# A change to a kernel

A Trainium2 kernel in raw Bass. Each change is traced through the code before it is run; then its result is given, and at the end why.

## The inputs

The reference program's inputs, by name, type and shape:

~~~text
L0_attn_x: float32 [1, 4096, 256]
L0_attn_in_ln_w: float32 [256]
L0_attn_in_ln_b: float32 [256]
L0_attn_q_ln_w: float32 [256]
L0_attn_q_ln_b: float32 [256]
L0_attn_k_ln_w: float32 [256]
L0_attn_k_ln_b: float32 [256]
L0_attn_out_ln_w: float32 [256]
L0_attn_out_ln_b: float32 [256]
L0_attn_W_in: float32 [256, 1024]
L0_attn_W_out: float32 [512, 256]
L0_attn_Wq: float32 [256, 512]
L0_attn_bq: float32 [512]
L0_attn_Wk: float32 [256, 512]
L0_attn_bk: float32 [512]
L0_attn_smear_factor: float32 [16]
L0_attn_log_scale: float32 [16]
L0_ffn_wqkv: float32 [2, 256, 1536]
L0_ffn_q_scale: float32 [2, 64]
L0_ffn_k_scale: float32 [2, 64]
L0_ffn_wo: float32 [2, 512, 256]
L0_ffn_ln_g: float32 [2, 256]
L0_ffn_ln_b: float32 [2, 256]
L0_ffn_w1: float32 [2, 256, 1364]
L0_ffn_b1: float32 [2, 1364]
L0_ffn_w2: float32 [2, 682, 256]
L0_ffn_b2: float32 [2, 256]
~~~

## The kernel

This version passes the check below. Parts that the changes do not touch are left out, as marked.

~~~python
from contextlib import ExitStack
import numpy as np
import concourse.bass as bass
from concourse import mybir
F32 = mybir.dt.float32
F32R = mybir.dt.float32r
ALU = mybir.AluOpType
ACT = mybir.ActivationFunctionType
AX_X = mybir.AxisListType.X
P = 128
D = 256
DC = D // P
TOKENS = 4096
NW = TOKENS // P
LAYERS = 2
IN_ROWS = 6 * DC
NORM_ROWS = 10 * DC
UNITS = LAYERS * NW
EPS = 1e-5
MH, MD = 16, 32
ME = MH * MD
MG = ME // P
MR = P // MD
MV = MD + 1
H, HD = 8, 64
E = H * HD
HP = H // 2
QK_SCALE = 8.0
HID = int(D * 4 * 2 / 3)
HC = -(-HID // P)
HIDP = HC * P
TAIL = HID - (HC - 1) * P
ROWS = NORM_ROWS + LAYERS * 2 * HC
MASKED = 1e30
SHIFTS = ((0, 112), (112, P - 1))
STEP_HEADS = {"a0": (0, 2), "a1": (1, 3), "b0": (4, 6), "b1": (5, 7)}
# ... lines 37 to 56 left out
    before = np.where(i >= j, f(0), f(MASKED)).astype(f)
# ... lines 58 to 64 left out
    at, n = {}, 0
    for name, a in parts.items():
        at[name] = (n, n + a.shape[1])
# ... lines 68 to 80 left out
    def __init__(self, k, c, low):
        self.k, self.c, self.low = k, c, low
        self.parity = c % 2
    def number(self):
        return 2 * self.k + self.c
    def back(self, d):
        return Unit(self.k, self.c - d, self.low - d)
    def exists(self):
        return self.low >= 0
    def turn(self):
        return self.k + self.c // 2
class Steps:
    def __init__(self, sem, names):
        self.sem, self.names, self.next = sem, names.split(), 0
    def done(self, name):
        assert self.names[self.next] == name, (self.names[self.next], name)
        self.next = (self.next + 1) % len(self.names)
        return self.sem
    def at(self, name, unit):
        return len(self.names) * unit.number() + self.names.index(name) + 1
def build(nc, x_d, in_w, in_b, q_w, q_b, k_w, k_b, out_w, out_b, W_in, W_out, Wq, bq, Wk, bk,
          smear, log_scale, wqkv, q_scale, k_scale, wo, ln_g, ln_b, w1, b1, w2, b2,
          table_d, rot_d, table_at, out_d):
    TW = table_d.shape[1]
    x2_d = nc.dram_tensor("x2_between_layers", [TOKENS, D], F32, kind="Internal").ap()
    s_d = nc.dram_tensor("s_between_passes", [TOKENS, D], F32, kind="Internal").ap()
    x_f = x_d.rearrange("a t d -> (a t) d")
    out_f = out_d.rearrange("a t d -> (a t) d")
    with ExitStack() as ctx:
        def sb(name, shape):
            return ctx.enter_context(nc.sbuf_tensor(name, shape, F32))
        def sb_halves(name, shape):
            with nc.sbuf_tensor(name + "_in", shape, F32) as loaded:
                pass
            return sb(name, shape), loaded
        def sem(name):
            return ctx.enter_context(nc.semaphore(name))
        table = sb("table", [P, TW])
        def tab(name):
            a, b = table_at[name]
            return table[:, a:b]
# ... lines 122 to 149 left out
        zero_col = sb("zero_col", [P, 1])
        paced = sb("paced", [P, 1 + len(STEP_HEADS)])
        x_s = sb("x_s", [P, 2, D])
        xn = sb("xn", [P, 2, D])
# ... lines 154 to 189 left out
        xT = sb("xT", [P, 2, DC, P + 1])
# ... lines 191 to 222 left out
        bank = [ctx.enter_context(nc.psum_tensor(f"bank{i}", [P, 512], F32)) for i in range(8)]
        mix_bank = bank[0:2]
        proj_bank = bank[2]
# ... lines 226 to 234 left out
        norm_dve = Steps(sem("norm_dve"), "stat aggr var xn sq var2 xh")
        norm_pool = Steps(sem("norm_pool"), "rstd rstd2")
        proj_pe = Steps(sem("proj_pe"), "xt q k v qt kt")
        proj_act = Steps(sem("proj_act"), "halo xt q k square v qt kt")
        proj_dve = Steps(sem("proj_dve"), "xl sqsum clip cos rot knorm ql kl")
# ... lines 240 to 251 left out
        x_loaded = [sem(f"x_loaded{i}") for i in range(2)]
# ... lines 253 to 278 left out
        ROWS_DMAS = 6
        MLP_ROWS_DMAS = 4 + 4 * LAYERS
        SMALL_DMAS = 4 + 2 * LAYERS + 2
        MIX_W_DMAS = 3
        PADS = 3
        W1_DMAS = 2
        W2_DMAS = 2
        QKV_CUT = {0: 0, NW: 1}
        WO_CUT = {1: 0, NW + 1: 1}
        W1_FOLD = {1: 0, NW + 2: 1}
        POOL_SETUP = 6
        ONCE = Unit(0, 0, 0)
        block = ctx.enter_context(nc.Block())
        row = lambda u: bass.ds(u.number() * P, P)
        window = lambda u: u if u.low < NW else u.back(NW)
        layer = lambda u: 0 if u.low < NW else 1
        def halved(ap):
            return ap.bitcast(F32R)
        def iterations(eng, body):
            edge = 4
            for first, last in ((0, NW), (NW, UNITS)):
                for i in range(first, first + edge):
                    body(Unit(i // 2, i % 2, i))
                low = first + edge
                with eng.Fori(low // 2, last // 2 - 1) as k:
                    body(Unit(k, 0, low))
                    body(Unit(k, 1, low))
                for i in range(last - 2, last):
                    body(Unit(i // 2, i % 2, i))
            for i in range(UNITS, UNITS + 3):
                body(Unit(i // 2, i % 2, i))
        def turn_bank(u, a):
            return proj_bank if u.low < NW else mix_bank[a]
        def norm_cols(n):
            return cols[:, n * DC:(n + 1) * DC]
        def streams(i):
            return (i if i.low < NW else None,
                    i if i.low < UNITS else None,
                    i.back(1) if 1 <= i.low < UNITS + 1 else None,
                    i.back(2) if 2 <= i.low < UNITS + 2 else None,
                    i.back(3) if i.low >= NW + 3 else None)
# ... lines 320 to 329 left out
            def everywhere(v):
                return v.unsqueeze(0).to_broadcast([P, v.shape[0]])
            def load_wqkv(l):
                sp.dma_start(wqkv_in[:, 1, :, :], wqkv[l].rearrange("(c p) n -> p c n", p=P)).then_inc(wqkv_loaded, 16)
            def load_wo(l):
                sp.dma_start(wo_in[:, 1, :, :], wo[l].rearrange("(c p) n -> p c n", p=P)).then_inc(wo_loaded, 16)
            def load_w1(l):
                w1_v = w1[l].rearrange("(c p) (a n) -> p c a n", p=P, a=2)
                w1_t = w1_s[:, :, :].rearrange("p c (a n) -> p c a n", a=2)
                for a in range(2):
                    sp.dma_start(w1_t[:, :, a, 0:HID], w1_v[:, :, a, :]).then_inc(w1_loaded, 16)
            def load_w2(l):
                sp.dma_start(w2_s[:, 0:HC - 1, :],
                             w2[l][0:(HC - 1) * P, :].rearrange("(m p) n -> p m n", p=P)).then_inc(w2_loaded, 16)
                sp.dma_start(w2_s[0:TAIL, HC - 1, :], w2[l][(HC - 1) * P:HID, :]).then_inc(w2_loaded, 16)
            def load_b2(l):
                sp.dma_start(b2_s[:, :], everywhere(b2[l])).then_inc(b2_loaded, 16)
# ... lines 347 to 384 left out
                        sp.wait_ge(norm_dve.sem, norm_dve.at("xn", n.back(2)))
# ... lines 386 to 391 left out
                        sp.wait_ge(proj_pe.sem, proj_pe.at("xt", n.back(2)))
                    else:
                        sp.wait_ge(norm_dve.sem, norm_dve.at("xn", n.back(2)))
# ... lines 395 to 462 left out
        def _(pool):
# ... lines 464 to 474 left out
            def root(out, in_, w):
                return pool.tensor_tensor(out, in_, half_neg[:, 0:w], ALU.pow)
            def body(i):
# ... lines 478 to 484 left out
                if proj is not None:
# ... lines 486 to 492 left out
                    pool.tensor_tensor(rot_t[:, :, :, :],
                                       rot_s[:, p, :, :].unsqueeze(2).to_broadcast([P, 4, 2, HD // 2]),
                                       rot_scale[layer(u)][:, :, :, :], ALU.mult).then_inc(proj_pool.done("table"), 1)
                if proj is not None:
                    u = proj
                    pool.wait_ge(proj_act.sem, proj_act.at("k", u))
                    pool.wait_ge(proj_pool.sem, proj_pool.at("table", u))
                    r5 = raw[:, :].rearrange("p (a h s f) -> p a h s f", a=2, h=H, s=2)
# ... lines 501 to 513 left out
                if proj is not None:
                    u, p = proj, proj.parity
                    pool.wait_ge(proj_dve.sem, proj_dve.at("clip", u))
                    root(inv_norm[:, p, :], sq_clip[:, :], 2 * H).then_inc(proj_pool.done("inv"), 1)
                if mix is not None:
# ... lines 519 to 544 left out
                if att_u is not None:
                    if window(att_u).low == 0:
                        pool.wait_ge(b2_loaded, 16 * (layer(att_u) + 1))
                    pool.wait_ge(att_dve.sem, att_dve.at("x1", att_u))
                    pool.tensor_tensor(x1b[:, att_u.parity, :], x1[:, att_u.parity, :], b2_s[:, :],
# ... lines 550 to 569 left out
            def norm1(n):
                pool.wait_ge(norm_dve.sem, norm_dve.at("var", n))
                root(small_x[:, 1:2], small_x[:, 0:1], 1).then_inc(norm_pool.done("rstd"), 1)
            def norm2(n):
                pool.wait_ge(norm_dve.sem, norm_dve.at("var2", n))
                root(small_x[:, 3:4], small_x[:, 2:3], 1).then_inc(norm_pool.done("rstd2"), 1)
            iterations(pool, body)
        @block.scalar
        def _(act):
            def copy(out, in_):
                return act.activation(out, in_, ACT.Copy)
            act.wait_ge(mix_w_loaded, 16 * MIX_W_DMAS)
# ... lines 582 to 591 left out
            def cut_qkv(l, name, cols):
                act.wait_ge(wqkv_loaded, 16 * (l + 1))
                copy(halved(wqkv_s[:, 0, :, cols]), wqkv_in[:, 1, :, cols]).then_inc(setup_act.done(f"{name}_{l}"), 1)
            def cut_wo(l):
                act.wait_ge(wo_loaded, 16 * (l + 1))
                copy(halved(wo_s[:, 0, :, :]), wo_in[:, 1, :, :]).then_inc(setup_act.done(f"wo_{l}"), 1)
            def exps(step, a):
                s = list(STEP_HEADS).index(step)
                act.wait_ge(att_dve.sem, att_dve.at("s" + step, a))
                for j, h in enumerate(STEP_HEADS[step]):
                    c = 2 * s + j
                    ins = act.activation(prob[:, h, :], prob[:, h, :], ACT.Exp, bias=row_min[:, c:c + 1],
                                         scale=-1.0, accum_out=row_sum[:, c:c + 1])
                ins.then_inc(att_act.done("e" + step), 1)
            def turned(step, half, a, b):
                act.wait_ge(att_pe.sem, att_pe.at("t" + step, a))
                copy(pT[:, half, :, :], b[:, :].rearrange("p (b i) -> p b i", b=4))\
                    .then_inc(att_act.done("t" + step), 1)
            def last_gates(m):
                bias = b1_s[layer(m)]
                act.wait_ge(mlp_pe.sem, mlp_pe.at("ga", m))
                for j in range(4, HC):
                    ins = act.activation(gel[:, j, :], mlp_bank[0][:, (j - 4) * P:(j - 3) * P], ACT.Gelu,
                                         bias=bias[:, HC + j:HC + j + 1])
                ins.then_inc(mlp_act.done("ga"), 1)
            def body(i):
                mix, proj, a, m, f = streams(i)
                if i.low in QKV_CUT:
                    cut_qkv(QKV_CUT[i.low], "q", slice(0, E))
                if proj is not None:
                    act.wait_ge(proj_pe.sem, proj_pe.at("xt", proj))
                    if proj.back(1).exists():
                        act.wait_ge(proj_dve.sem, proj_dve.at("xl", proj.back(1)))
                    if window(proj).low > 0:
                        copy(halved(xT[:, :, 1, 0:1]), halved(xT[:, :, 1, P:P + 1])).then_inc(proj_act.done("halo"), 1)
                    else:
                        copy(halved(xT[:, :, 1, 0:1]), zero_col[:, :].unsqueeze(1).to_broadcast([P, 2, 1]))\
                            .then_inc(proj_act.done("halo"), 1)
                    act.wait_ge(proj_act.sem, proj_act.at("halo", proj))
                    copy(halved(xT[:, 0, :, 1:P + 1]), proj_bank[:, 0:D].rearrange("p (c t) -> p c t", c=DC))\
                        .then_inc(proj_act.done("xt"), 1)
                if mix is not None:
                    act.wait_ge(mix_pe.sem, mix_pe.at("xt", mix))
                    copy(halved(xhT[:, 0, :, :]), mix_bank[0][:, 0:D].rearrange("p (c t) -> p c t", c=DC))\
                        .then_inc(mix_act.done("xt"), 1)
                if i.low in QKV_CUT:
                    cut_qkv(QKV_CUT[i.low], "kv", slice(E, 3 * E))
                if f is not None:
                    act.wait_ge(mlp_dve.sem, mlp_dve.at("x2", f))
                    act.activation(y_tanh, x2[:, :], ACT.Tanh, scale=0.5).then_inc(fin_act.done("tanh"), 1)
                if a is not None:
                    exps("a0", a)
                if proj is not None:
                    act.wait_ge(proj_pe.sem, proj_pe.at("q", proj))
                    copy(raw[:, 0:E], proj_bank[:, :]).then_inc(proj_act.done("q"), 1)
                if a is not None:
                    exps("a1", a)
                    exps("b0", a)
                if proj is not None:
                    act.wait_ge(proj_pe.sem, proj_pe.at("k", proj))
                    copy(raw[:, E:2 * E], proj_bank[:, :]).then_inc(proj_act.done("k"), 1)
                if m is not None:
                    act.wait_ge(mlp_pe.sem, mlp_pe.at("ht", m))
                    copy(hT_n[:, :, :], mlp_bank[1][:, 0:D].rearrange("p (c t) -> p c t", c=DC))\
                        .then_inc(mlp_act.done("ht"), 1)
                if proj is not None:
                    act.wait_ge(proj_act.sem, proj_act.at("k", proj))
                    act.activation(rot[:, :], raw[:, :], ACT.Square).then_inc(proj_act.done("square"), 1)
                if a is not None:
                    for k in range(2):
# ... lines 662 to 672 left out
                if m is not None:
                    bias = b1_s[layer(m)]
                    if f is not None:
                        act.wait_ge(fin_dve.sem, fin_dve.at("u", window(f)))
                    act.wait_ge(mlp_pe.sem, mlp_pe.at("g0", m))
                    for j in range(4):
# ... lines 679 to 702 left out
                if proj is not None:
                    act.wait_ge(proj_pe.sem, proj_pe.at("v", proj))
                    if a is not None:
                        act.wait_ge(att_pe.sem, att_pe.at("pvb", a))
                    copy(v_loc[:, proj.parity, :], proj_bank[:, :]).then_inc(proj_act.done("v"), 1)
                if proj is not None:
                    act.wait_ge(proj_pe.sem, proj_pe.at("qt", proj))
                    copy(halved(qT[:, 0, :, :]), turn_bank(proj, 0)[:, :].rearrange("p (g i) -> p g i", g=HP))\
                        .then_inc(proj_act.done("qt"), 1)
                if m is not None and mix is not None:
                    last_gates(m)
                if mix is not None:
                    act.wait_ge(mix_pe.sem, mix_pe.at("gt", mix))
                    copy(goT, mix_bank[0][:, :].rearrange("p (g i) -> p g i", g=MG))\
                        .then_inc(mix_act.done("gt"), 1)
                if proj is not None:
                    act.wait_ge(proj_pe.sem, proj_pe.at("kt", proj))
                    if window(proj).low == 0:
                        copy(halved(kT[:, :, :, 1 - proj.parity, :]),
                             zero_col[:, :].unsqueeze(1).unsqueeze(2).to_broadcast([P, 2, HP, P]))
                    copy(halved(kT[:, 0, :, proj.parity, :]), turn_bank(proj, 1)[:, :].rearrange("p (g i) -> p g i", g=HP))\
                        .then_inc(proj_act.done("kt"), 1)
            iterations(act, body)
        @block.vector
        def _(dve):
            spread = rot_other[:, 0:3 * DC * P].rearrange("p (n c t) -> p n c t", n=3, c=DC)
            def pace(at=0):
                dve.memset(paced[:, at:at + 1], 0.0)
            def norm1(n):
                p = n.parity
                dve.wait_ge(x_loaded[p], 16 * (n.turn() + 1))
                dve.bn_stats(stats_x[:, :], x_s[:, p, :]).then_inc(norm_dve.done("stat"), 1)
                dve.wait_ge(norm_dve.sem, norm_dve.at("stat", n))
                pace()
                dve.bn_aggr(mv_x[:, :], stats_x[:, :]).then_inc(norm_dve.done("aggr"), 1)
                dve.wait_ge(norm_dve.sem, norm_dve.at("aggr", n))
                dve.tensor_scalar(small_x[:, 0:1], mv_x[:, 1:2], EPS, None, ALU.add)\
                   .then_inc(norm_dve.done("var"), 1)
            def norm2(n):
                p = n.parity
                dve.wait_ge(norm_pool.sem, norm_pool.at("rstd", n))
                if n.back(2).exists():
                    dve.wait_ge(att_dve.sem, att_dve.at("x1", n.back(2)))
                dve.tensor_scalar(xn[:, p, :], x_s[:, p, :], mv_x[:, 0:1], small_x[:, 1:2],
                                  ALU.subtract, ALU.mult).then_inc(norm_dve.done("xn"), 1)
                dve.tensor_scalar(small_x[:, 2:3], mv_x[:, 1:2], small_x[:, 1:2], small_x[:, 1:2],
                                  ALU.mult, ALU.mult).then_inc(norm_dve.done("sq"), 1)
                dve.wait_ge(norm_dve.sem, norm_dve.at("sq", n))
                dve.tensor_scalar(small_x[:, 2:3], small_x[:, 2:3], EPS, None, ALU.add)\
                   .then_inc(norm_dve.done("var2"), 1)
            def norm3(n):
                p = n.parity
                dve.wait_ge(norm_pool.sem, norm_pool.at("rstd2", n))
                if n.back(1).exists():
                    dve.wait_ge(mix_pe.sem, mix_pe.at("xt", n.back(1)))
                dve.tensor_scalar(xh[:, :], xn[:, p, :], small_x[:, 3:4], None, ALU.mult)\
                   .then_inc(norm_dve.done("xh"), 1)
            def scores(step, a, b):
                s = list(STEP_HEADS).index(step)
                at = (2 if window(a).low == 0 else a.parity) * P
                mask = masks[:, at:at + 2 * P]
                dve.wait_ge(att_pe.sem, att_pe.at("s" + step, a))
                pace(1 + s)
                for j, h in enumerate(STEP_HEADS[step]):
                    c = 2 * s + j
                    ins = dve.tensor_tensor_reduce(prob[:, h, :], b[:, j * 2 * P:(j + 1) * 2 * P], mask,
                                                   inv_norm[:, a.parity, h:h + 1], 3e38, ALU.add, ALU.min,
                                                   row_min[:, c:c + 1])
                ins.then_inc(att_dve.done("s" + step), 1)
            def weigh(step, a):
                s = list(STEP_HEADS).index(step)
                dve.wait_ge(att_act.sem, att_act.at("e" + step, a))
                dve.reciprocal(row_inv[:, 2 * s:2 * s + 2], row_sum[:, 2 * s:2 * s + 2])\
                   .then_inc(att_dve.done("r" + step), 1)
                dve.wait_ge(att_dve.sem, att_dve.at("r" + step, a))
                for j, h in enumerate(STEP_HEADS[step]):
                    c = 2 * s + j
                    ins = dve.tensor_scalar(prob[:, h, :], prob[:, h, :], row_inv[:, c:c + 1], None, ALU.mult)
                ins.then_inc(att_dve.done("n" + step), 1)
            def heads(ap):
                return ap.rearrange("p (h d) -> p h d", d=MD)
# ... lines 784 to 800 left out
            def state_add(mix, g):
                k = str(g // 2)
                b = mix_bank[g // 2][:, 0:2 * MR * MV].rearrange("p (g c) -> p g c", g=2)
                dve.wait_ge(mix_pe.sem, mix_pe.at("st" + k, mix))
                dve.wait_ge(mix_pool.sem, mix_pool.at("sdec", mix))
                for r in range(MR):
                    rows, cols = slice(r * MD, (r + 1) * MD), slice(r * MV, (r + 1) * MV)
                    ins = dve.tensor_tensor(state[rows, g:g + 2, cols], b[rows, :, cols],
                                            state[rows, g:g + 2, cols], ALU.add)
                ins.then_inc(mix_dve.done("st" + k), 1)
            def decay_scores(mix, r):
                b = mix_bank[r % 2][:, :].rearrange("p (g i) -> p g i", g=MG)
                dve.wait_ge(mix_pe.sem, mix_pe.at(f"s{r}", mix))
                dve.tensor_tensor(att[:, r, 0:MG // 2, :], b[:, 0:MG // 2, :], decay[:, r, :, :], ALU.mult)
                dve.tensor_tensor(att[:, r, MG // 2:MG, :], b[:, MG // 2:MG, :],
                                  causal.unsqueeze(1).to_broadcast([P, MG // 2, P]), ALU.mult)\
                   .then_inc(mix_dve.done(f"s{r}"), 1)
            def hidden_tail(m):
                bias = b1_s[layer(m)]
                dve.wait_ge(mlp_act.sem, mlp_act.at("ga", m))
                for j in range(4, HC):
                    ins = dve.scalar_tensor_tensor(hid[:, j, :], mlp_bank[0][:, (j - 2) * P:(j - 1) * P],
                                                   bias[:, j:j + 1], gel[:, j, :], ALU.add, ALU.mult)
                ins.then_inc(mlp_dve.done("ga"), 1)
            def first_norm():
                norm1(Unit(0, 0, 0))
                norm2(Unit(0, 0, 0))
                norm3(Unit(0, 0, 0))
# ... lines 829 to 840 left out
            def low(w, w_in, c, scale):
                return dve.scalar_tensor_tensor(halved(w[:, 1, c, :]), w_in[:, 1, c, :], norm_cols(scale)[:, c:c + 1],
                                                w[:, 0, c, :], ALU.mult, ALU.subtract)
# ... lines 844 to 883 left out
            def cut_qkv(l, name, cols):
                dve.wait_ge(setup_act.sem, setup_act.at(f"{name}_{l}", ONCE))
                dve.tensor_tensor(halved(wqkv_s[:, 1, :, cols]), wqkv_in[:, 1, :, cols], wqkv_s[:, 0, :, cols],
                                  ALU.subtract).then_inc(setup_dve.done(f"{name}_{l}"), 1)
            def cut_wo(l):
                dve.wait_ge(setup_act.sem, setup_act.at(f"wo_{l}", ONCE))
                dve.tensor_tensor(halved(wo_s[:, 1, :, :]), wo_in[:, 1, :, :], wo_s[:, 0, :, :], ALU.subtract)\
                   .then_inc(setup_dve.done(f"wo_{l}"), 1)
            def low_out(a, first, name, steps):
                dve.wait_ge(att_act.sem, att_act.at(name, a))
                dve.tensor_tensor(halved(oT[:, 1, first:first + 2, :]),
                                  att_bank[1][:, 0:2 * P].rearrange("p (b i) -> p b i", b=2),
                                  oT[:, 0, first:first + 2, :], ALU.subtract).then_inc(att_dve.done(steps), 1)
            def low_turned(u, name, done, halves, b):
                dve.wait_ge(proj_act.sem, proj_act.at(name, u))
                dve.tensor_tensor(halved(halves[:, 1]), b[:, :].rearrange("p (g i) -> p g i", g=HP), halves[:, 0],
                                  ALU.subtract).then_inc(proj_dve.done(done), 1)
            def low_x(xt, b):
                return dve.tensor_tensor(halved(xt[:, 1, :, :]), b[:, 0:D].rearrange("p (c t) -> p c t", c=DC),
                                         xt[:, 0, :, :], ALU.subtract)
            def fold(l):
                at = NORM_ROWS + l * 2 * HC
                dve.wait_ge(setup_pe.sem, setup_pe.at(f"b1_{l}", ONCE))
                dve.tensor_tensor(b1_s[l][:, :], proj_bank[:, 0:2 * HC], cols[:, at:at + 2 * HC], ALU.add)\
                   .then_inc(setup_dve.done(f"b1_{l}"), 1)
                for c in range(DC):
                    ins = dve.tensor_scalar(w1_s[:, c, :], w1_s[:, c, :], norm_cols(6 + 2 * l)[:, c:c + 1],
                                            None, ALU.mult)
                ins.then_inc(setup_dve.done(f"w1_{l}"), 1)
            def body(i):
                mix, u, a, m, f = streams(i)
                nxt = i.back(-1) if i.low + 1 < NW else None
                if i.low in QKV_CUT:
                    cut_qkv(QKV_CUT[i.low], "q", slice(0, E))
                if i.low in W1_FOLD:
                    fold(W1_FOLD[i.low])
                if u is not None:
                    dve.wait_ge(proj_act.sem, proj_act.at("xt", u))
                    low_x(xT[:, :, :, 1:P + 1], proj_bank).then_inc(proj_dve.done("xl"), 1)
                if mix is not None:
                    dve.wait_ge(mix_act.sem, mix_act.at("xt", mix))
                    low_x(xhT, mix_bank[0]).then_inc(mix_dve.done("xl"), 1)
                if i.low in QKV_CUT:
                    cut_qkv(QKV_CUT[i.low], "kv", slice(E, 3 * E))
                if 1 <= i.low <= NW:
                    y = i.back(1)
                    dve.wait_ge(mix_pool.sem, mix_pool.at("yrstd", y))
                    dve.tensor_scalar(y_n[:, :], mix_bank[1][:, 0:D], mv_y[:, 0:1], small_y[:, 1:2], ALU.subtract, ALU.mult)\
# ... lines 932 to 934 left out
                if m is not None:
                    dve.wait_ge(shifted[m.parity], 48 * (m.turn() + 1))
                    dve.bn_stats(stats_h[:, 0:6], x1[:, m.parity, 0:P])
                    dve.bn_stats(stats_h[:, 6:12], x1_shift[:, m.parity, :]).then_inc(mlp_dve.done("stat"), 1)
# ... lines 939 to 985 left out
                if u is not None:
                    dve.wait_ge(proj_act.sem, proj_act.at("square", u))
                    dve.tensor_reduce(sq_sum[:, :], rot[:, :].rearrange("p (h d) -> p h d", d=HD), AX_X, ALU.add)\
                       .then_inc(proj_dve.done("sqsum"), 1)
                    dve.wait_ge(proj_dve.sem, proj_dve.at("sqsum", u))
                    dve.tensor_scalar(sq_clip[:, :], sq_sum[:, :], 1e-24, None, ALU.max)\
                       .then_inc(proj_dve.done("clip"), 1)
                if a is not None and mix is not None:
                    scores("b1", a, att_bank[0])
# ... lines 995 to 1015 left out
                if u is not None:
                    four = lambda ap: ap.rearrange("p (a h d) -> p a h d", a=2, h=H)
                    dve.wait_ge(proj_pool.sem, proj_pool.at("table", u))
                    dve.tensor_tensor(four(rot[:, :]), four(raw[:, :]),
                                      rot_t[:, 0:2, :, :].rearrange("p a s f -> p a (s f)").unsqueeze(2)
                                      .to_broadcast([P, 2, H, HD]), ALU.mult).then_inc(proj_dve.done("cos"), 1)
                if a is not None:
                    low_out(a, 0, "pva", "la")
                if u is not None:
                    dve.wait_ge(proj_pool.sem, proj_pool.at("other", u))
                    dve.wait_ge(proj_dve.sem, proj_dve.at("cos", u))
                    dve.tensor_tensor(rot[:, :], rot[:, :], rot_other[:, :], ALU.add)\
                       .then_inc(proj_dve.done("rot"), 1)
                if i.low in WO_CUT:
                    cut_wo(WO_CUT[i.low])
# ... lines 1031 to 1035 left out
                if u is not None:
                    k_h = rot[:, E:2 * E].rearrange("p (h d) -> p h d", d=HD)
                    dve.wait_ge(proj_pool.sem, proj_pool.at("inv", u))
                    dve.wait_ge(proj_dve.sem, proj_dve.at("rot", u))
                    dve.tensor_tensor(k_h, k_h, inv_norm[:, u.parity, H:2 * H].unsqueeze(2).to_broadcast([P, H, HD]),
                                      ALU.mult).then_inc(proj_dve.done("knorm"), 1)
                if m is not None:
                    bias = b1_s[layer(m)]
# ... lines 1044 to 1070 left out
                if a is not None:
# ... lines 1072 to 1074 left out
                    else:
                        res = x_res
                        dve.wait_ge(res_loaded[a.parity], 16 * (window(a).turn() + 1))
                    dve.tensor_tensor(x1[:, a.parity, :], att_bank[2][:, 0:D], res[:, a.parity, :], ALU.add)\
                       .then_inc(att_dve.done("x1"), 1)
# ... lines 1080 to 1084 left out
                    mix_read(mix, 2)
                if mix is not None:
                    state_add(mix, 0)
                if nxt is not None:
                    norm3(nxt)
                if mix is not None:
                    state_add(mix, 2)
                if u is not None and mix is not None:
                    low_turned(u, "kt", "kl", kT[:, :, :, u.parity, :], turn_bank(u, 1))
                if m is not None:
                    dve.wait_ge(mlp_pe.sem, mlp_pe.at("w2", m))
                    dve.wait_ge(att_pool.sem, att_pool.at("x1b", m))
                    if layer(m) == 1:
                        dve.wait_ge(x2_stored, 16 * NW)
                    elif m.back(1).exists():
                        dve.wait_ge(x2_stored, 16 * m.number())
                    dve.tensor_tensor(x2[:, :], mlp_bank[1][:, 0:D], x1b[:, m.parity, :], ALU.add)\
                       .then_inc(mlp_dve.done("x2"), 1)
                if mix is not None:
# ... lines 1104 to 1114 left out
        def _(pe):
            def mm(out, lhsT, rhs, first, last):
                return pe.matmul(out, lhsT, rhs, start=first, stop=last)
            def mm3(out, left, right, first, last):
                for n, (a, b) in enumerate(((1, 0), (0, 1), (0, 0))):
                    ins = pe.matmul(out, halved(left[:, a]), halved(right[:, b]), start=first and n == 0,
                                    stop=last and n == 2)
                return ins
            def transposes(out, parts):
                for j, part in enumerate(parts):
                    ins = pe.transpose(out[:, j * P:(j + 1) * P], part, ident)
                return ins
# ... lines 1127 to 1144 left out
            pe.wait_ge(setup_dve.sem, setup_dve.at("bias", ONCE))
            pe.wait_ge(setup_pool, POOL_SETUP)
            def proj_bank_free(u):
                if u.low <= NW:
                    pe.wait_ge(proj_dve.sem, proj_dve.at("kl", u.back(1)))
                else:
                    pe.wait_ge(proj_act.sem, proj_act.at("v", u.back(1)))
            def fold(i, l):
                pe.wait_ge(w1_loaded, 16 * W1_DMAS * (l + 1))
                proj_bank_free(i)
                for j in range(2 * HC):
                    for c in range(DC):
                        ins = mm(proj_bank[:, j:j + 1], w1_s[:, c, j * P:(j + 1) * P],
                                 norm_cols(7 + 2 * l)[:, c:c + 1], c == 0, c == DC - 1)
                ins.then_inc(setup_pe.done(f"b1_{l}"), 1)
                pe.wait_ge(setup_dve.sem, setup_dve.at(f"b1_{l}", ONCE))
            def att_scores(half, a, banks):
                for j in range(2):
                    for n, (lo_q, lo_k) in enumerate(((1, 0), (0, 1), (0, 0))):
                        for s in range(2):
                            h = STEP_HEADS[f"{half}{s}"][j]
                            rows = slice(HD * (h % 2), HD * (h % 2) + HD)
                            ins = pe.matmul(banks[s][:, j * 2 * P:(j + 1) * 2 * P],
                                            halved(qT[rows, lo_q, h // 2, :]),
                                            halved(kT[rows, lo_k, h // 2, :, :].rearrange("p s j -> p (s j)")),
                                            start=n == 0, stop=n == 2)
                            if j == 1 and n == 2:
                                ins.then_inc(att_pe.done(f"s{half}{s}"), 1)
            def att_turn(step, a, b):
                pe.wait_ge(att_dve.sem, att_dve.at("n" + step, a))
                parts = [prob[:, h, s * P:(s + 1) * P] for h in STEP_HEADS[step] for s in range(2)]
                transposes(b, parts).then_inc(att_pe.done("t" + step), 1)
            def att_values(half, a, b):
                for j in range(2):
                    for slot in range(2):
                        for s in range(2):
                            h = STEP_HEADS[f"{half}{s}"][j]
                            out = b[HD * (h % 2):HD * (h % 2) + HD, j * P:(j + 1) * P]
                            ins = mm(out, v_loc[:, slot, h * HD:(h + 1) * HD], pT[:, s, 2 * j + slot, :],
                                     slot == 0, slot == 1)
                ins.then_inc(att_pe.done("pv" + half), 1)
            def mix_linear(mix, step, b, w, col):
                for c in range(DC):
                    ins = mm3(b[:, :], xhT[:, :, c, :], w[:, :, c, col:col + ME], c == 0, c == DC - 1)
                ins.then_inc(mix_pe.done(step), 1)
            def proj_linear(u, step, col):
                for c in range(DC):
                    ins = mm3(proj_bank[:, :], xT[:, :, c, 1 - c:1 - c + P], wqkv_s[:, :, c, col:col + E],
                              c == 0, c == DC - 1)
                ins.then_inc(proj_pe.done(step), 1)
            def hidden(m, b, at, first, count):
                for j in range(count):
                    for c in range(DC):
                        ins = mm(b[:, (at + j) * P:(at + j + 1) * P], w1_s[:, c, (first + j) * P:(first + j + 1) * P],
                                 hT_n[:, c, :], c == 0, c == DC - 1)
                return ins
            def out_projection(a):
                if window(a).low == 0:
                    pe.wait_ge(setup_dve.sem, setup_dve.at(f"wo_{layer(a)}", ONCE))
                pe.wait_ge(att_dve.sem, att_dve.at("lb", a))
                for g in range(HP):
                    ins = mm3(att_bank[2][:, 0:D], oT[:, :, g, :], wo_s[:, :, g, :], g == 0, g == HP - 1)
                ins.then_inc(att_pe.done("wo"), 1)
            def turn_q(u):
                if u.low < NW:
                    pe.wait_ge(proj_act.sem, proj_act.at("v", u))
                if u.low == NW:
                    pe.wait_ge(y_dve.sem, y_dve.at("yn", u.back(1)))
                pe.wait_ge(proj_dve.sem, proj_dve.at("rot", u))
                transposes(turn_bank(u, 0), [rot[:, g * P:(g + 1) * P] for g in range(HP)])\
                    .then_inc(proj_pe.done("qt"), 1)
            def turn_k(u):
                if u.low < NW:
                    pe.wait_ge(proj_dve.sem, proj_dve.at("ql", u))
                pe.wait_ge(proj_dve.sem, proj_dve.at("knorm", u))
                transposes(turn_bank(u, 1), [rot[:, E + g * P:E + (g + 1) * P] for g in range(HP)])\
                    .then_inc(proj_pe.done("kt"), 1)
            def project_q(u):
                if window(u).low == 0:
                    pe.wait_ge(setup_dve.sem, setup_dve.at(f"q_{layer(u)}", ONCE))
                pe.wait_ge(proj_dve.sem, proj_dve.at("xl", u))
                proj_linear(u, "q", 0)
            def first_gates(m):
                if window(m).low == 0:
                    pe.wait_ge(setup_dve.sem, setup_dve.at(f"w1_{layer(m)}", ONCE))
                pe.wait_ge(mlp_act.sem, mlp_act.at("ht", m))
                if m.back(1).exists():
                    pe.wait_ge(mlp_dve.sem, mlp_dve.at("ga", m.back(1)))
                hidden(m, mlp_bank[0], 0, HC, 4).then_inc(mlp_pe.done("g0"), 1)
            def state_sum(mix, k):
                pe.wait_ge(mix_dve.sem, mix_dve.at(f"o{k}", mix))
                pe.wait_ge(mix_pool.sem, mix_pool.at("kdec", mix))
                for g in (2 * k, 2 * k + 1):
                    at = (g % 2) * MR * MV
                    ins = mm(mix_bank[k][:, at:at + MR * MV], k_dec[:, g * P:(g + 1) * P],
                             v_mix[:, g * MR:(g + 1) * MR, :].rearrange("p h d -> p (h d)"), True, True)
                ins.then_inc(mix_pe.done(f"st{k}"), 1)
            def mlp_out(m, first, last):
                if first == 0:
                    if window(m).low == 0:
                        pe.wait_ge(w2_loaded, 16 * W2_DMAS * (layer(m) + 1))
                    pe.wait_ge(mlp_dve.sem, mlp_dve.at("a0", m))
                if last > 4:
                    pe.wait_ge(mlp_dve.sem, mlp_dve.at("ga", m))
                for j in range(first, last):
                    ins = mm(mlp_bank[1][:, 0:D], hid[:, j, :], w2_s[:, j, :], j == 0, j == HC - 1)
                if last == HC:
                    ins.then_inc(mlp_pe.done("w2"), 1)
            def mix_scores(mix, first):
                for g in range(MG):
                    for r in (first, first + 1):
                        rows = slice(r * MD, (r + 1) * MD)
                        ins = mm(mix_bank[r % 2][:, g * P:(g + 1) * P], kT_mix[rows, g, :], qT_mix[rows, g, :],
                                 True, True)
                        if g == MG - 1:
                            ins.then_inc(mix_pe.done(f"s{r}"), 1)
            def mix_out(mix, g):
                q_g = qT_dec[:, g, :] if g < MG // 2 else qT_mix[:, g, :]
                at = (g % 2) * MR * MV
                mm(mix_bank[g // 2][:, at:at + MR * MV], q_g, state[:, g, :], True, False)
                for r in range(MR):
                    ins = mm(mix_bank[g // 2][:, at + r * MV:at + (r + 1) * MV], att[:, r, g, :],
                             v_mix[:, g * MR + r, :], False, r == MR - 1)
                if g % 2 == 1:
                    ins.then_inc(mix_pe.done(f"o{g // 2}"), 1)
            def body(i):
                mix, u, a, m, f = streams(i)
                if i.low in W1_FOLD:
                    fold(i, W1_FOLD[i.low])
                if u is not None:
                    if layer(u) == 0:
                        pe.wait_ge(norm_dve.sem, norm_dve.at("xn", u))
                        src = xn
                    else:
                        pe.wait_ge(x_loaded[u.parity], 16 * (u.turn() + 1))
                        src = x_s
                    if u.back(1).exists():
                        proj_bank_free(u)
                    transposes(proj_bank, [src[:, u.parity, c * P:(c + 1) * P] for c in range(DC)])\
                        .then_inc(proj_pe.done("xt"), 1)
                if mix is not None:
                    pe.wait_ge(norm_dve.sem, norm_dve.at("xh", mix))
                    if mix.back(1).exists():
                        pe.wait_ge(mix_act.sem, mix_act.at("gt", mix.back(1)))
                    transposes(mix_bank[0], [xh[:, c * P:(c + 1) * P] for c in range(DC)])\
                        .then_inc(mix_pe.done("xt"), 1)
                if a is not None:
                    pe.wait_ge(proj_dve.sem, proj_dve.at("kl", a))
                    if a.back(1).exists():
                        pe.wait_ge(att_dve.sem, att_dve.at("lb", a.back(1)))
# ... lines 1295 to 1304 left out
                if mix is not None:
                    pe.wait_ge(mix_dve.sem, mix_dve.at("xl", mix))
                    mix_linear(mix, "q", mix_bank[0], wq_s, 0)
                if mix is not None:
# ... lines 1309 to 1311 left out
                if u is not None:
                    if window(u).low == 0:
                        pe.wait_ge(setup_dve.sem, setup_dve.at(f"kv_{layer(u)}", ONCE))
                    pe.wait_ge(proj_act.sem, proj_act.at("q", u))
                    proj_linear(u, "k", E)
                if m is not None:
# ... lines 1318 to 1334 left out
                if a is not None:
                    pe.wait_ge(att_act.sem, att_act.at("ta1", a))
                    pe.wait_ge(proj_act.sem, proj_act.at("v", a))
                    att_values("a", a, att_bank[1])
                if m is not None:
# ... lines 1340 to 1347 left out
                if u is not None and mix is None:
                    pe.wait_ge(proj_act.sem, proj_act.at("k", u))
                    proj_linear(u, "v", 2 * E)
                if a is not None:
# ... lines 1352 to 1357 left out
                if u is not None and mix is not None:
                    pe.wait_ge(proj_act.sem, proj_act.at("k", u))
                    proj_linear(u, "v", 2 * E)
                if a is not None:
# ... lines 1362 to 1370 left out
                    turn_q(u)
                if mix is not None:
                    pe.wait_ge(mix_act.sem, mix_act.at("kt", mix))
                    pe.wait_ge(mix_act.sem, mix_act.at("qt", mix))
                    mix_scores(mix, 0)
                if m is not None and mix is None:
                    mlp_out(m, 0, 4)
                if u is not None and mix is None:
                    turn_k(u)
                if m is not None and mix is not None:
                    hidden(m, mlp_bank[0], 2, 4, 2).then_inc(mlp_pe.done("ga"), 1)
                if mix is not None:
                    pe.wait_ge(mix_dve.sem, mix_dve.at("s0", mix))
                    pe.wait_ge(mix_dve.sem, mix_dve.at("s1", mix))
                    mix_scores(mix, 2)
                if a is not None:
                    out_projection(a)
                if mix is not None:
                    pe.wait_ge(mix_pool.sem, mix_pool.at("qdec", mix))
# ... lines 1390 to 1420 left out
_INS = ["x", "in_ln_w", "in_ln_b", "q_ln_w", "q_ln_b", "k_ln_w", "k_ln_b", "out_ln_w", "out_ln_b",
        "W_in", "W_out", "Wq", "bq", "Wk", "bk", "smear_factor", "log_scale"]
_FFN = ["wqkv", "q_scale", "k_scale", "wo", "ln_g", "ln_b", "w1", "b1", "w2", "b2"]
def kernel(**inputs):
# ... lines 1425 to 1431 left out
    for name, a in named:
        a = np.ascontiguousarray(inputs[name] if a is None else a)
        arrays[f"in_{name}"] = a
        args.append(nc.dram_tensor(f"in_{name}", a.shape, mybir.dt.from_np(a.dtype), kind="ExternalInput").ap())
    out = nc.dram_tensor("out_0", [1, TOKENS, D], F32, kind="ExternalOutput").ap()
# ... lines 1437 to 1440 left out
~~~

## The check

Each version is built for the chip and then run in the instruction-level simulator with its race detector on. The run must end, and the outputs must be finite and agree with the reference within bounds. A version can fail by a data race, a semaphore race, a deadlock, NaN or inf, wrong values, a read of memory that it has not written, or a refusal by the build. The simulator fills memory that was never written with NaN and refuses most reads of bytes that still belong to an earlier tile.

## Change 1, to the kernel above

~~~diff
--- before.py
+++ after.py
@@ -607,6 +607,18 @@
                 act.wait_ge(att_pe.sem, att_pe.at("t" + step, a))
                 copy(pT[:, half, :, :], b[:, :].rearrange("p (b i) -> p b i", b=4))\
                     .then_inc(att_act.done("t" + step), 1)
+            def turned_x(u):
+                act.wait_ge(proj_pe.sem, proj_pe.at("xt", u))
+                if u.back(1).exists():
+                    act.wait_ge(proj_dve.sem, proj_dve.at("xl", u.back(1)))
+                if window(u).low > 0:
+                    copy(halved(xT[:, :, 1, 0:1]), halved(xT[:, :, 1, P:P + 1])).then_inc(proj_act.done("halo"), 1)
+                else:
+                    copy(halved(xT[:, :, 1, 0:1]), zero_col[:, :].unsqueeze(1).to_broadcast([P, 2, 1]))\
+                        .then_inc(proj_act.done("halo"), 1)
+                act.wait_ge(proj_act.sem, proj_act.at("halo", u))
+                copy(halved(xT[:, 0, :, 1:P + 1]), proj_bank[:, 0:D].rearrange("p (c t) -> p c t", c=DC))\
+                    .then_inc(proj_act.done("xt"), 1)
             def last_gates(m):
                 bias = b1_s[layer(m)]
                 act.wait_ge(mlp_pe.sem, mlp_pe.at("ga", m))
@@ -618,18 +630,8 @@
                 mix, proj, a, m, f = streams(i)
                 if i.low in QKV_CUT:
                     cut_qkv(QKV_CUT[i.low], "q", slice(0, E))
-                if proj is not None:
-                    act.wait_ge(proj_pe.sem, proj_pe.at("xt", proj))
-                    if proj.back(1).exists():
-                        act.wait_ge(proj_dve.sem, proj_dve.at("xl", proj.back(1)))
-                    if window(proj).low > 0:
-                        copy(halved(xT[:, :, 1, 0:1]), halved(xT[:, :, 1, P:P + 1])).then_inc(proj_act.done("halo"), 1)
-                    else:
-                        copy(halved(xT[:, :, 1, 0:1]), zero_col[:, :].unsqueeze(1).to_broadcast([P, 2, 1]))\
-                            .then_inc(proj_act.done("halo"), 1)
-                    act.wait_ge(proj_act.sem, proj_act.at("halo", proj))
-                    copy(halved(xT[:, 0, :, 1:P + 1]), proj_bank[:, 0:D].rearrange("p (c t) -> p c t", c=DC))\
-                        .then_inc(proj_act.done("xt"), 1)
+                if proj is not None and proj.low <= NW:
+                    turned_x(proj)
                 if mix is not None:
                     act.wait_ge(mix_pe.sem, mix_pe.at("xt", mix))
                     copy(halved(xhT[:, 0, :, :]), mix_bank[0][:, 0:D].rearrange("p (c t) -> p c t", c=DC))\
@@ -722,6 +724,8 @@
                              zero_col[:, :].unsqueeze(1).unsqueeze(2).to_broadcast([P, 2, HP, P]))
                     copy(halved(kT[:, 0, :, proj.parity, :]), turn_bank(proj, 1)[:, :].rearrange("p (g i) -> p g i", g=HP))\
                         .then_inc(proj_act.done("kt"), 1)
+                if proj is not None and NW <= proj.low and proj.low + 1 < UNITS:
+                    turned_x(proj.back(-1))
             iterations(act, body)
         @block.vector
         def _(dve):
@@ -901,6 +905,9 @@
             def low_x(xt, b):
                 return dve.tensor_tensor(halved(xt[:, 1, :, :]), b[:, 0:D].rearrange("p (c t) -> p c t", c=DC),
                                          xt[:, 0, :, :], ALU.subtract)
+            def low_turned_x(u):
+                dve.wait_ge(proj_act.sem, proj_act.at("xt", u))
+                low_x(xT[:, :, :, 1:P + 1], proj_bank).then_inc(proj_dve.done("xl"), 1)
             def fold(l):
                 at = NORM_ROWS + l * 2 * HC
                 dve.wait_ge(setup_pe.sem, setup_pe.at(f"b1_{l}", ONCE))
@@ -917,9 +924,8 @@
                     cut_qkv(QKV_CUT[i.low], "q", slice(0, E))
                 if i.low in W1_FOLD:
                     fold(W1_FOLD[i.low])
-                if u is not None:
-                    dve.wait_ge(proj_act.sem, proj_act.at("xt", u))
-                    low_x(xT[:, :, :, 1:P + 1], proj_bank).then_inc(proj_dve.done("xl"), 1)
+                if u is not None and u.low <= NW:
+                    low_turned_x(u)
                 if mix is not None:
                     dve.wait_ge(mix_act.sem, mix_act.at("xt", mix))
                     low_x(xhT, mix_bank[0]).then_inc(mix_dve.done("xl"), 1)
@@ -1091,6 +1097,8 @@
                     state_add(mix, 2)
                 if u is not None and mix is not None:
                     low_turned(u, "kt", "kl", kT[:, :, :, u.parity, :], turn_bank(u, 1))
+                if u is not None and mix is None and u.low + 1 < UNITS:
+                    low_turned_x(u.back(-1))
                 if m is not None:
                     dve.wait_ge(mlp_pe.sem, mlp_pe.at("w2", m))
                     dve.wait_ge(att_pool.sem, att_pool.at("x1b", m))
@@ -1151,7 +1159,10 @@
                     pe.wait_ge(proj_act.sem, proj_act.at("v", u.back(1)))
             def fold(i, l):
                 pe.wait_ge(w1_loaded, 16 * W1_DMAS * (l + 1))
-                proj_bank_free(i)
+                if i.low <= NW:
+                    proj_bank_free(i)
+                else:
+                    pe.wait_ge(proj_dve.sem, proj_dve.at("xl", i))
                 for j in range(2 * HC):
                     for c in range(DC):
                         ins = mm(proj_bank[:, j:j + 1], w1_s[:, c, j * P:(j + 1) * P],
@@ -1205,6 +1216,17 @@
                 for g in range(HP):
                     ins = mm3(att_bank[2][:, 0:D], oT[:, :, g, :], wo_s[:, :, g, :], g == 0, g == HP - 1)
                 ins.then_inc(att_pe.done("wo"), 1)
+            def turn_x(u):
+                if layer(u) == 0:
+                    pe.wait_ge(norm_dve.sem, norm_dve.at("xn", u))
+                    src = xn
+                else:
+                    pe.wait_ge(x_loaded[u.parity], 16 * (u.turn() + 1))
+                    src = x_s
+                if u.back(1).exists():
+                    proj_bank_free(u)
+                transposes(proj_bank, [src[:, u.parity, c * P:(c + 1) * P] for c in range(DC)])\
+                    .then_inc(proj_pe.done("xt"), 1)
             def turn_q(u):
                 if u.low < NW:
                     pe.wait_ge(proj_act.sem, proj_act.at("v", u))
@@ -1271,17 +1293,8 @@
                 mix, u, a, m, f = streams(i)
                 if i.low in W1_FOLD:
                     fold(i, W1_FOLD[i.low])
-                if u is not None:
-                    if layer(u) == 0:
-                        pe.wait_ge(norm_dve.sem, norm_dve.at("xn", u))
-                        src = xn
-                    else:
-                        pe.wait_ge(x_loaded[u.parity], 16 * (u.turn() + 1))
-                        src = x_s
-                    if u.back(1).exists():
-                        proj_bank_free(u)
-                    transposes(proj_bank, [src[:, u.parity, c * P:(c + 1) * P] for c in range(DC)])\
-                        .then_inc(proj_pe.done("xt"), 1)
+                if u is not None and u.low <= NW:
+                    turn_x(u)
                 if mix is not None:
                     pe.wait_ge(norm_dve.sem, norm_dve.at("xh", mix))
                     if mix.back(1).exists():
@@ -1377,6 +1390,8 @@
                     mlp_out(m, 0, 4)
                 if u is not None and mix is None:
                     turn_k(u)
+                    if u.low + 1 < UNITS:
+                        turn_x(u.back(-1))
                 if m is not None and mix is not None:
                     hidden(m, mlp_bank[0], 2, 4, 2).then_inc(mlp_pe.done("ga"), 1)
                 if mix is not None:
~~~

### Trace

1. The diff, hunk by hunk.
 - ACT: new `turned_x(u)` holds the old block (halo copy, then `proj_bank` into `xT[:, 0]`).
 - ACT body: the top call is limited to `proj.low <= NW`.
 - ACT body end: `turned_x(proj.back(-1))` for `NW <= proj.low` and `proj.low + 1 < UNITS`, after `kt`.
 - DVE: new `low_turned_x(u)`; its top call is limited to `u.low <= NW`, and a new call for u+1 stands before the `x2` block.
 - PE `fold`: past NW it waits on `xl` of i instead of `proj_bank_free(i)`.
 - PE: `turn_x` holds the old transposes; top call for `u.low <= NW`, new call for u+1 after `turn_k(u)` when mix is None.
 - No new buffer, bank or semaphore; `xT`, `x_s`, `proj_bank`, `proj_pe/act/dve` and `x_loaded` are touched.

2. Is each unit turned exactly once on all three engines? NW=32, UNITS=64. Units 0..32 are turned at the top. In layer 1, mix is None exactly when i.low >= 32, so i=32 turns 33, and i=62 turns 63. At i=63, 64 < 64 is false. Later iterations have u None. Inside the Fori of layer 1, `low` is 36: the top call is off and the tail call is on. Layer 0's Fori has low 4: top on, tail off. The three engines use equivalent conditions, so the count closes.

3. Indices of `u.back(-1)` in the Fori. Unit(k,1,36).back(-1) is Unit(k,2,37): number 2k+2, parity 0, turn k+1. The wait is `x_loaded[0]` at 16*(k+2), right for unit 2k+2. Its `back(1)` is Unit(k,1,36), number 2k+1. `layer` gives 1, and `window(u).low` is 5, so the halo is the copied one. For 33 the window is 1, also copied; only 32 takes zeros, at the top.

4. Does `Steps.done` still accept the order? PE per layer-1 iteration: q k v qt kt, then xt of the next; the list "xt q k v qt kt" wraps there. ACT: after kt come halo and xt, matching the wrap. DVE: `xl` of u+1 must follow `kl` of u. The printed `kl` is for mix not None; the layer-1 `kl` is in left-out lines. Were it after the new call, `done` would raise at the build. No printed line settles this; the printed remainder after the new call up to the `x2` block contains no `kl`.

5. PSUM: can `turn_x(u+1)` overwrite `proj_bank` while someone reads? Layer-1 readers: ACT copies q, k, v and xt, DVE reads in `low_x`, and `fold`. `turn_bank` gives mix banks for `u.low >= NW`, so qt, kt and their low parts do not touch it. `proj_bank_free(u+1)` has low >= 33 and waits `proj_act.at("v", u)`. ACT's v copy follows its q and k copies, and PE's q waited on `xl(u)`. All readers are covered. For u=32 the top call waits `kl` of 31, as printed.

6. `xT`: does ACT overwrite columns that PE still reads for v(u)? `proj_linear(u, "v", ...)` is issued on PE before `turn_x(u+1)`, and the Trainium skill states that matmuls start and complete in program order. ACT waits `proj_pe.at("xt", u+1)`, so v(u) has finished reading. The halo reads column P of both halves: the low half was written by DVE and is covered by the wait on `xl(u)`. The high half was written by ACT, and DVE waited for that before `xl(u)`. DVE's new low write waits on `xt(u+1)` of ACT, which waited on the same PE step. PE issues no `xT` read between `turn_x(u+1)` and q of u+1, and that q waits on `xl(u+1)` through `project_q`.

7. The halo-to-xt hazard on ACT: the second copy overwrites column P, which the halo reads. `act.wait_ge(proj_act.sem, proj_act.at("halo", u))` was carried over. Closed.

8. `fold` at i=34. Unit 34's transposes are already in `proj_bank` from iteration 33, so `v(33)` would be too weak. The new wait is `xl` of 34. DVE reaches it after ACT `xt(34)`, so both readers are done before PE writes `proj_bank[:, 0:2*HC]`. DVE's `xl(34)` is in its iteration 33, ahead of `fold(1)` in iteration 34, so the two do not wait on each other. DVE then reads the bias after `setup_pe`, and PE waits `setup_dve` b1_1 before q(34). At i=1, the old wait remains, and unit 1 is turned after the fold. Closed.

9. Deadlock through PE. After `turn_k(u)`, PE now waits on ACT's v(u), before `out_projection(a)`. ACT's v needs PE v(u) and `pvb(a)`. No att_values stands between `turn_q` and `out_projection`, and `out_projection` needs `lb`, so pvb lies earlier; it is not behind the new wait. The layer-1 `ga` matmuls are left out; printed ACT code after v runs `last_gates` only with mix, so their exact place is not visible.
 DVE reaches `low_turned_x(u+1)` after x1(a), which depends on PE's out projection; PE's `turn_x` does not depend on x1 of iteration u. ACT's `turned_x` follows kt(u), which needs `knorm` from earlier DVE work. No cycle among the three in the printed lines.

10. Deadlock through the loads. PE now asks for `x_loaded` of u+1 within iteration u. SP's reuse wait in the visible branch is `proj_pe.at("xt", n.back(2))`: for n=u+1 that is xt(u-1), already issued at the end of iteration u-2, or at the top for 32. If the load stood in SP after a wait on x1(a) or x2(m) of the same iteration, a cycle would arise. Those lines are partly left out. In layer 0, DVE runs `norm3(nxt)` before x2(m), and that chain needs unit i+1's x within body i, so there the load is ahead of x2(m) of the same iteration. This supports an early load but does not show the layer-1 order.

11. Reuse of `x_s` after an earlier xt. SP overwrites a slot for n after xt(n-2); the transposes completed by then have read the slot. Earlier transposition only releases it earlier. `res` for the layer-1 residual is `x_res` with its own semaphore in the printed branch, so x1 does not need `x_s`. The x_loaded count still cannot advance two loads ahead, since each reload follows the consumer of the same parity.

12. Weighing. The riskiest new access is the early transposition into `proj_bank`, closed by `proj_act.at("v", u.back(1))`, with fold's case closed by the wait on `xl` of i. Remaining exposure is the unseen place of layer-1 `kl`, of the layer-1 `ga` matmuls and of SP's load. No fault follows from the printed lines; the forecast is a pass.

Verdict before the run: it passes the check (chance of passing: 82 in 100).

### Result

The version passed the check. It also gave the right result on a Trainium2 chip.

## Why change 1 passed

A near version failed with a data race:

~~~text
PsumBankConflict: PSUM bank conflict (core 0): PE WRITE(bank2) and the earlier Activation READ(bank2) both use PSUM bank 2, partitions 0-31, and nothing orders them: the earlier instruction is Activation instruction #1168 and engine PE is only synchronized with Activation instructions through #1165.
Prior Instruction I-2075 : ACT Activation wait:S[proj_act]>=273 out=[dt.float32r@xT_set+1:[[516, 128], [129, 2], [1, 128]]] in=[dt.float32@bank2_set:[[512, 128], [1, 256]], 0, 1, 0] func=ActivationFunctionType.Copy  update:S[proj_act]++1
[cut]
~~~

From that version to this one:

~~~diff
--- before.py
+++ after.py
@@ -1160,5 +1160,8 @@
             def fold(i, l):
                 pe.wait_ge(w1_loaded, 16 * W1_DMAS * (l + 1))
-                proj_bank_free(i)
+                if i.low <= NW:
+                    proj_bank_free(i)
+                else:
+                    pe.wait_ge(proj_dve.sem, proj_dve.at("xl", i))
                 for j in range(2 * HC):
                     for c in range(DC):
~~~

It could most easily have broken in `fold` at unit 34 (`W1_FOLD = {1: 0, NW + 2: 1}`). The change puts unit 34's transposes into `proj_bank` (bank2) during iteration 33, before `fold` overwrites that bank in iteration 34. What keeps it right is `pe.wait_ge(proj_dve.sem, proj_dve.at("xl", i))`. DVE signals `xl` only after waiting for ACT's `xt` copy and reading the bank itself, so one wait covers both readers.

The near version still called `proj_bank_free(i)` there, which waits for `v` of unit 33: 8·33+5+1 = 270 on `proj_act`. The message names an ACT Copy from bank2 into `xT` with `wait:S[proj_act]>=273`. That is `halo` of unit 34 (8·34+1), so it is the copy that signals `xt` of unit 34. Its PE writer is not named, but in the printed code only `fold` writes the bank between unit 34's transposes and `q` of unit 34, which waits on `xl` of 34; the one differing hunk is the wait in `fold`. By the code DVE's `xl` read of the bank was equally unordered; the printed message does not show that.

In the kernel before the change the weak wait sufficed, because `fold` ran before unit 34's transposes.

The deciding rule, that two engines on one bank and quadrant must be ordered, is in the message and in the Trainium skill's PSUM page. The near version on a chip: not run.

The trace in hindsight. Step 8 decided it: it found that `v(33)` would be too weak once unit 34's transposes are already in the bank, and that `xl` of 34 covers both readers. The near version's message confirms the first for ACT's copy, and the pass bears out the second.

Steps 4, 9 and 10 left open the place of layer-1 `kl`, the layer-1 `ga` matmuls and SP's load, all in left-out lines. Step 11 took the printed `x_res` branch as layer 1's, though its condition is left out. The pass settles that the build accepted the order of `kl` and that the run did not deadlock on the load; it does not show where those lines stand.

To carry over. When a producer into a shared PSUM bank is moved an iteration earlier, recheck every other writer of that bank that used to run before it: its wait must now cover the moved data's readers, on all engines, not the previous unit's last reader.
